# A change to a kernel

A Trainium2 kernel in raw Bass. Each change is traced through the code before it is run; then its result is given, and at the end why.

## The inputs

From the reference program:

~~~python
kernel_name = 'mk_macaron_d4_jaxref_r8_e5b5d1'
~~~

The reference program's inputs, by name, type and shape:

~~~text
L0_attn_hidden_states: float32 [1, 1024, 256]
L0_attn_Wq: float32 [128, 256]
L0_attn_Wk: float32 [32, 256]
L0_attn_Wv: float32 [32, 256]
L0_attn_Wo: float32 [256, 128]
L0_attn_v_emb0: float32 [128]
L0_attn_v_emb1: float32 [128]
L0_attn_tau: float32 []
L0_ffn_wq_gate: int32 [704, 256]
L0_ffn_s_gate: float32 [704]
L0_ffn_wq_up: int32 [704, 256]
L0_ffn_s_up: float32 [704]
L0_ffn_wq_down: int32 [256, 704]
L0_ffn_s_down: float32 [256]
L1_attn_A_log: float32 [256, 16]
L1_attn_x_proj_w: float32 [32, 256]
L1_attn_x_proj_b: float32 [32]
L1_attn_dt_proj_w: float32 [256, 256]
L1_attn_dt_proj_b: float32 [256]
L1_attn_out_proj_w: float32 [256, 256]
L1_attn_out_proj_b: float32 [256]
L1_ffn_w_router: float32 [256, 16]
L1_ffn_we1: float32 [16, 256, 128]
L1_ffn_we3: float32 [16, 256, 128]
L1_ffn_we2: float32 [16, 128, 256]
L1_ffn_ws1: float32 [256, 512]
L1_ffn_ws3: float32 [256, 512]
L1_ffn_ws2: float32 [512, 256]
L2_attn_Wq: float32 [192, 256]
L2_attn_Wk: float32 [192, 256]
L2_attn_Wv: float32 [384, 256]
L2_attn_Wb: float32 [6, 256]
L2_attn_Wa: float32 [6, 256]
L2_attn_A_log: float32 [6]
L2_attn_dt_bias: float32 [6]
L2_attn_conv_wq: float32 [192, 4]
L2_attn_conv_wk: float32 [192, 4]
L2_attn_conv_wv: float32 [384, 4]
L2_attn_Wg: float32 [384, 256]
L2_attn_norm_w: float32 [64]
L2_attn_Wo: float32 [256, 384]
L2_ffn_ln_w: float32 [256]
L2_ffn_ff_ln_w: float32 [256]
L2_ffn_wq: float32 [256, 2048]
L2_ffn_wk: float32 [256, 512]
L2_ffn_wv: float32 [256, 512]
L2_ffn_wo: float32 [2048, 256]
L2_ffn_wg: float32 [256, 16]
L2_ffn_w1: float32 [16, 256, 256]
L2_ffn_w3: float32 [16, 256, 256]
L2_ffn_w2: float32 [16, 256, 256]
L3_attn_A_l: float32 [32, 32]
L3_attn_r_l: float32 [1]
L3_attn_B_l: float32 [32, 32]
L3_attn_C_l: float32 [32, 32]
L3_ffn_Wr: float32 [256, 8]
L3_ffn_Wg: float32 [8, 256, 256]
L3_ffn_Wu: float32 [8, 256, 256]
L3_ffn_Wd: float32 [8, 256, 256]
~~~

## The kernel

This version passes the check below. Parts that the changes do not touch are left out, as marked.

~~~python
from contextlib import ExitStack
import concourse.bass as bass
import numpy as np
from concourse import mybir
F32 = mybir.dt.float32
F32R = mybir.dt.float32r
BF16 = mybir.dt.bfloat16
I32 = mybir.dt.int32
ALU = mybir.AluOpType
ACT = mybir.ActivationFunctionType
AX = mybir.AxisListType
P = 128
T = 1024
D = 256
NT = T // P
KD = D // P
HALF = 512
NH = T // HALF
# ... lines 19 to 22 left out
class Core:
    def __init__(self, nc, dram):
        self.nc, self.dram = nc, dram
        self.n = 0
        self.used = []
# ... lines 28 to 38 left out
class Stage:
    def __init__(self, core):
        self.nc, self.core = core.nc, core
        core.n += 1
        self.tag = f"_{core.n}"
        self.stack = ExitStack()
        self.sems = []
    def sb(self, name, shape, dt=F32):
        return self.stack.enter_context(self.nc.sbuf_tensor(name + self.tag, shape, dt))
    def ps(self, name, shape):
        return self.stack.enter_context(self.nc.psum_tensor(name + self.tag, shape, F32))
    def sem(self, name):
        s = self.nc.alloc_semaphore(name + self.tag)
        self.sems.append(s)
        return s
# ... lines 54 to 56 left out
        core = self.core
# ... lines 58 to 61 left out
def chain(engine, semaphore, start=0):
# ... lines 63 to 91 left out
class Norm:
    def __init__(self, s, core, kind, weight=None):
        nc = core.nc
        self.nc, self.core, self.kind = nc, core, kind
        self.base = core.acc if kind == "rms" else core.x
        self.rows = s.sb("rows", [P, NT, D]) if kind == "both" else core.xn
        self.stats = s.sb("stats", [P, NT, 6])
        self.mv = s.sb("mean_var", [P, NT, 2])
        self.sq = s.sb("mean_square", [P, NT])
        self.std = s.sb("std", [P, 2, NT])
        self.rstd = s.sb("rstd", [P, 2, NT])
        self.shift = s.sb("minus_mean", [P, 2, NT])
        (self.step, self.var_ready, self.std_ready, self.shift_ready, self.even_rows, self.odd_rows,
         self.turned) = (s.sem(n) for n in (
             "norm_step", "var_ready", "std_ready", "shift_ready", "even_rows_ready", "odd_rows_ready", "rows_turned"))
        self.weight = weight
        if weight is not None:
            self.wcol = s.sb("wcol", [P, KD])
            self.w_loaded = s.sem("norm_weight_loaded")
# ... lines 111 to 192 left out
def layernorm(core, kind="plain", weight=None):
# ... lines 194 to 196 left out
    psT = s.ps("psT", [P, NH, KD, HALF])
# ... lines 198 to 230 left out
class Router:
    def __init__(self, s, core, name, experts, top, gain, rest=0, rest_gain=0.0):
        self.nc, self.core = core.nc, core
        self.name, self.experts, self.top, self.gain, self.rest, self.rest_gain = name, experts, top, gain, rest, rest_gain
        self.wr = s.sb("w_router", [P, KD, experts])
        self.w = [s.sb(f"w_router_part{m}", [P, KD, experts], F32R) for m in range(2)]
        self.lg = s.sb("logits", [P, NT, experts])
        self.top8 = s.sb("top8", [P, NT, 8])
        self.key8 = s.sb("key8", [P, NT, 8])
        self.cut = s.sb("cut", [P, NT, experts])
        self.kept = s.sb("kept", [P, NT, experts])
        self.ex = s.sb("exps", [P, NT, experts])
        self.den = s.sb("den", [P, NT])
        self.rden = s.sb("rden", [P, NT])
        self.lgT = s.sb("logitsT", [32, T])
        self.gT = s.sb("gatesT", [32, T])
        self.restrow = s.sb("rest_rows", [max(rest, 1), T])
        (self.loaded, self.rounded, self.split, self.lgT_ps, self.lgT_sb, self.logits, self.rel, self.exps, self.gates, self.gT_ps, self.gT_sb,
         self.stored, self.step, self.rest_set, self.rest_stored) = (s.sem(n) for n in (
             "router_loaded", "router_rounded", "router_split", "logitsT_psum", "logitsT_sbuf", "logits_ready", "shifted_ready", "exps_ready",
             "gates_ready", "gatesT_psum", "gatesT_sbuf", "gates_stored", "route_step", "rest_set", "rest_stored"))
# ... lines 252 to 332 left out
def norm_ffn(core, weights, chunks, gates_per_pair, routing=None, kind="plain", norm_weight=None):
# ... lines 334 to 339 left out
    W = 3 * D
# ... lines 341 to 377 left out
    with s.block() as block:
# ... lines 379 to 551 left out
        def _(dve):
# ... lines 553 to 555 left out
            for half in range(NH):
                for k in range(KD):
                    dve.wait_ge(x_round, 2 * half + k + 1)
                    first_part = xr[0][:, k, cols(half)].bitcast(F32)
# ... lines 560 to 620 left out
def l3_attention(core):
# ... lines 622 to 626 left out
    mask = s.sb("mask", [P, KD, D])
    uw = s.sb("uw", [R, 2, D])
    att = s.sb("att", [P, KD, D])
    xatt = s.sb("xatt", [R, D])
    add = s.sb("add", [P, NT, D])
# ... lines 632 to 639 left out
    with s.block() as block:
        @block.sync
        def _(sp):
            for sb, name, sem in zip((mats, rcol, mask), ("l3_abc", "l3_r", "l3_mask"), loads):
# ... lines 644 to 664 left out
        def _(act):
            act.wait_ge(uw_ps, 1)
            nc.scalar.activation(uw[:], psU[:], ACT.Copy).then_inc(uw_sb, 1)
# ... lines 668 to 670 left out
            nc.scalar.activation(xatt[:], psZ[0:R, 0, :], ACT.Copy).then_inc(xatt_sb, 1)
        @block.vector
        def _(dve):
# ... lines 674 to 676 left out
            nc.vector.tensor_tensor(att[:], att[:], mask[:], ALU.mult).then_inc(att_ready, 1)
# ... lines 678 to 688 left out
def l1_scan(core):
    nc, s = core.nc, Stage(core)
    x, xnT, ident = core.x, core.xnT, core.ident
    N = 16
    UNITS = 2 * N
# ... lines 694 to 724 left out
    whole = lambda ap: ap.rearrange("p h n -> p (h n)")
    with s.block() as block:
# ... lines 727 to 743 left out
        def _(pe):
# ... lines 745 to 760 left out
            for u in range(UNITS):
                pe.wait_ge(hc_done, u + 1)
                for half in range(NH):
                    add = nc.tensor.matmul(psY[:, u % 2, half, :], ident[:],
                                           hc[:, u % 2, half * HALF:(half + 1) * HALF],
                                           start=u < 2, stop=u >= UNITS - 2)
                add.then_inc(y_added, 1)
# ... lines 768 to 776 left out
        def _(act):
# ... lines 778 to 808 left out
            for c in range(KD):
                for half in range(NH):
                    nc.scalar.activation(yT[:, c, half * HALF:(half + 1) * HALF], psY[:, c, half, :],
                                         ACT.Copy).then_inc(y_sb, 1)
        @block.gpsimd
        def _(pool):
            pool.wait_ge(loads["l1_bout"], 16)
            nc.gpsimd.tensor_tensor(x[:], x[:], outb[:].unsqueeze(1).to_broadcast([P, NT, D]), ALU.add).then_inc(biased, 1)
# ... lines 817 to 825 left out
        def _(dve):
            dve.wait_ge(aexp, 1)
            nc.vector.tensor_scalar(nega[:], nega[:], -1.0, None, ALU.mult).then_inc(nega_done, 1)
            for c in range(KD):
                dve.wait_ge(ln_done, c + 1)
                nc.vector.tensor_tensor(dt[:, c, :], za[:, c, :], zr[:, c, :], ALU.add).then_inc(dt_done, 1)
# ... lines 832 to 843 left out
            for u in range(UNITS):
# ... lines 845 to 851 left out
                nc.vector.tensor_tensor_scan(hs[:, c, :], whole(psP[:, c, :, :]), dbx[:, c, :], 0.0, ALU.mult,
                                             ALU.add).then_inc(scan_done, 1)
            dve.wait_ge(biased, 1)
            xb = x[:, :, :].rearrange("p (b t) d -> p b (t d)", b=4)
            for b in range(4):
                dve.wait_ge(out_ps, b + 1)
                nc.vector.tensor_tensor(xb[:, b, :], psP[:, b // 2, b % 2, :], xb[:, b, :], ALU.add)
    s.close()
class GroupAttention:
# ... lines 861 to 867 stand in the diff
        self.k0 = [s.sb(f"first_keys_part{m}", [P, 2 * P], F32R) for m in range(2)]
        self.v = s.sb("v_parts", [P, NT, P], F32R)
        self.p = s.sb("probs", [P, 4, T])
        self.pT = [s.sb(f"probsT_part{m}", [P, self.PLACES, 4, P], F32R) for m in range(2)]
        self.shift = s.sb("o_second", [dv, HALF])
        self.negmax = s.sb("neg_max", [P, self.UNITS])
        self.rowsum = s.sb("row_sum", [P, self.UNITS])
        self.rinv = s.sb("row_inverse", [P, self.UNITS])
# ... lines 876 to 904 stand in the diff
        nc = self.nc
        nc.vector.tensor_copy(self.ident16[:], self.ident[:])
        nc.vector.tensor_copy(self.mask16[:], self.mask[:]).then_inc(self.const16, 1)
        dve.sem_inc(self.kept, 1)
    def run(self, engine, groups, start, step):
# ... lines 910 to 912 left out
        with engine.Fori(0, groups - 1) as g:
            for s in range(self.UNITS):
                step(g, s, False)
        for s in range(self.UNITS):
# ... lines 917 to 922 stand in the diff
            if not self.exists(n, last):
                return
# ... lines 925 to 940 left out
        def turn(g, n, last):
            if not self.exists(n, last):
# ... lines 943 to 982 stand in the diff
        nc = self.nc
        def exp(g, n, last):
            if not self.exists(n, last):
                return
# ... lines 987 to 993 stand in the diff
                                 accum_out=self.rowsum[:, at:at + 1]).then_inc(self.exped, 1)
        def step(g, s, last):
            if s % 4 == 3 and s > 0:
                act.wait_ge(self.valued, NT * g + s // 4 + 1)
                act.wait_ge(self.kept, NT * g + s // 4 + 1)
                nc.scalar.activation(self.shift[:], self.psO[64:64 + self.dv, :], ACT.Copy).then_inc(self.shifted, 1)
            exp(g, s + 7, last)
# ... lines 1001 to 1018 stand in the diff
            if self.exists(n, last):
                pool.wait_ge(self.inverted, self.UNITS * g + n + 1)
                w, at = self.blocks(n) * P, n % self.UNITS
                self.nc.gpsimd.tensor_tensor(self.p[:, n % 4, 0:w], self.p[:, n % 4, 0:w],
                                             self.rinv[:, at:at + 1].to_broadcast([P, w]),
                                             ALU.mult).then_inc(self.scaled, 1)
            self.hooks.pool_step(pool, g, s, last)
        self.run(pool, groups, lambda: None, step)
    def dve(self, dve, groups):
        nc = self.nc
        def maximum(g, n, last):
# ... lines 1030 to 1032 left out
            scores, at = self.psS[:, n % 2, :, :].rearrange("p b w -> p (b w)"), n % self.UNITS
            nc.vector.tensor_reduce(self.negmax[:, at:at + 1], scores[:, 0:self.blocks(n) * P], AX.X, ALU.max,
# ... lines 1035 to 1038 left out
        def step(g, s, last):
            n = s + 6
            if self.exists(n, last):
                dve.wait_ge(self.exped, self.UNITS * g + n + 1)
                at = n % self.UNITS
                nc.vector.reciprocal(self.rinv[:, at:at + 1], self.rowsum[:, at:at + 1]).then_inc(self.inverted, 1)
            maximum(g, s + 8, last)
            if s % 4 == 3 and s > 0:
                dve.wait_ge(self.shifted, NT * g + s // 4 + 1)
                for half in range(2):
                    pick = lambda ap: ap.rearrange("p (k h w) -> p k h w", h=2, w=P)[:, :, half, :]
                    done = self.hooks.keep(dve, g, self.tile(s), half, pick(self.psO[0:self.dv, :]),
                                           pick(self.shift[:]))
                done.then_inc(self.kept, 1)
# ... lines 1053 to 1066 stand in the diff
        pass
    def pe_step(self, pe, g, s, last):
        pass
    def act_step(self, act, g, s, last):
        pass
    def pool_step(self, pool, g, s, last):
        pass
    def dve_step(self, dve, g, s, last):
        pass
class Splits(Hooks):
# ... lines 1077 to 1080 left out
    def setup(self, s, nc, att, v_all, dv):
        self.nc, self.att, self.v_all, self.dv = nc, att, v_all, dv
# ... lines 1083 to 1085 left out
        to, n = g + n // 32, n % 32
# ... lines 1087 to 1106 left out
    def round_values(self, to, blocks):
        self.nc.gpsimd.tensor_copy(self.att.v[:, blocks, 0:self.dv],
                                   self.v_all[:, blocks, bass.ds(to * self.dv, self.dv)]).then_inc(self.v_round, 1)
# ... lines 1110 to 1132 left out
        if last or s not in self.ROUND_AT:
# ... lines 1134 to 1139 left out
    def pool_step(self, pool, g, s, last):
# ... lines 1141 to 1144 left out
        if s == 28:
            pool.wait_ge(self.att.valued, NT * g + 7)
            self.round_values(g + 1, slice(1, NT))
        if s == 31:
            pool.wait_ge(self.att.valued, NT * g + 8)
# ... lines 1150 to 1158 left out
            self.split_values(dve, g + 1, 1, slice(0, 1))
class L2Hooks(Splits):
    PROJECT = (1, 3, 5, 7, 10, 13)
# ... lines 1162 to 1167 stand in the diff
        nc = core.nc
        self.core, self.hT, self.acc = core, core.xnT, core.acc
        self.rope = s.sb("rope", [P, 2, T])
        self.wp = s.sb("w_group", [P, KD * (D + P)])
        self.wo = s.sb("w_o_group", [P, KD, D])
        self.oT = s.sb("oT", [P, KD, P])
        self.rot = s.sb("rotated", [P, 2, 2, HALF])
# ... lines 1175 to 1188 stand in the diff
                return kind, j
        return None, None
    def unit(self, u):
        pair, half = self.PIECES[u]
        return 0 if pair is None else pair + 1, half
# ... lines 1194 to 1207 stand in the diff
    def multiply(self, out, in_, u, r):
# ... lines 1209 to 1219 stand in the diff
    def copy_raw(self, act, to, u, bank):
        if u >= 2 or not isinstance(to, int):
            act.wait_ge(self.rotated, self.UNITS * to + u - 1)
        self.nc.scalar.activation(self.raw[:, u % 2, :], bank, ACT.Copy).then_inc(self.raw_done, 1)
    def swap_halves(self, sp, to, u):
        sp.wait_ge(self.raw_done, self.UNITS * to + u + 1)
# ... lines 1226 to 1228 left out
    def add(self, pool, to, u):
        pool.wait_ge(self.rotated, self.UNITS * to + u + 1)
        self.nc.gpsimd.tensor_tensor(self.whole[:, self.slot(u), :], self.rot[:, u % 2, 0, :], self.rot[:, u % 2, 1, :],
                                     ALU.add).then_inc(self.whole_done, 1)
# ... lines 1233 to 1242 left out
    def round_piece(self, to, i):
        if self.is_keys(i):
            first, _, whole = self.key_parts(i)
# ... lines 1246 to 1253 left out
    def split_piece(self, engine, to, i):
        if self.is_keys(i):
            first, second, whole = self.key_parts(i)
            e = self.nc.vector if i == 1 else self.nc.gpsimd
            return e.tensor_tensor(second, whole, first.bitcast(F32), ALU.subtract)
        pair, half = self.PIECES[i]
        cols = slice(half * HALF, (half + 1) * HALF)
        for m in range(2):
            rows, other = slice(64 * m, 64 * m + 64), slice(64 - 64 * m, 128 - 64 * m)
            if m:
                engine.wait_ge(self.part_split, 4 * to + 2 * (1 - half) + pair + 1)
            done = self.nc.gpsimd.tensor_tensor(self.att.q[other, 2 * pair + m, cols],
                                                self.whole[rows, 2 + 2 * pair + half, :],
                                                self.att.q[rows, 2 * pair + m, cols].bitcast(F32), ALU.subtract)
            if m == 0:
                done.then_inc(self.part_split, 1)
        return done
# ... lines 1271 to 1281 stand in the diff
            last = self.nc.tensor.matmul(self.late_banks[t % 2], self.hT[:, k, t * P:(t + 1) * P], self.wv[:, k, :],
                                         start=k == 0, stop=k == KD - 1)
        last.then_inc(self.v_ps, 1)
# ... lines 1285 to 1319 stand in the diff
        super().pool_step(pool, g, s, last)
        if s == -2:
            pool.wait_ge(self.v_sb, NT)
            self.round_values(0, slice(1, NT))
            self.round_values(0, slice(0, 1))
    def dve_step(self, dve, g, s, last):
        super().dve_step(dve, g, s, last)
        self.last = last
        if s == -1:
            self.split_values(dve, 0, 0, slice(1, NT))
            self.split_values(dve, 0, 1, slice(0, 1))
        if s in self.SWAPPED_AT and not last:
            self.rotate_swapped(dve, g + 1, self.SWAPPED_AT[s])
# ... lines 1333 to 1345 stand in the diff
    G, DV = 8, 64
# ... lines 1347 to 1353 stand in the diff
    psS = att.psS
# ... lines 1355 to 1361 stand in the diff
        def _(sp):
            def load(to, tile, name, sem):
                sp.dma_start(tile[:], core.dram[name][to]).then_inc(sem, 16)
            norm.load(sp)
            load(0, hooks.wp, "l2_wgroup", hooks.wp_loaded)
            sp.dma_start(hooks.rope[:], core.dram["l2_rope"]).then_inc(rope_loaded, 16)
            sp.dma_start(att_mask[:], core.dram["l2_mask"]).then_inc(mask_loaded, 16)
            sp.dma_start(wv[:], core.dram["l2_wv"]).then_inc(wv_loaded, 16)
            load(0, hooks.wo, "l2_wo", hooks.wo_loaded)
            for u in range(hooks.UNITS):
                hooks.swap_halves(sp, 0, u)
            load(1, hooks.wp, "l2_wgroup", hooks.wp_loaded)
            with sp.Fori(0, G - 2) as g:
# ... lines 1375 to 1385 stand in the diff
            norm.pool(pool)
            for u in range(3):
                hooks.add(pool, 0, u)
            hooks.pool_split(pool, 0, 0, lambda: None)
            hooks.add(pool, 0, 3)
            hooks.pool_split(pool, 0, 2, lambda: pool.wait_ge(hooks.whole_done, 4))
            for u in (4, 5):
                hooks.add(pool, 0, u)
            for i in (3, 4, 5, hooks.FIRST_KEYS):
                hooks.pool_split(pool, 0, i, lambda: pool.wait_ge(hooks.whole_done, 6))
            att.pool(pool, G)
        @block.tensor
        def _(pe):
            norm.pe(pe, lambda half, k: psS[:, half, k, :])
            pe.wait_ge(hooks.wp_loaded, 16)
            for u in range(hooks.UNITS):
# ... lines 1402 to 1408 stand in the diff
            pe.wait_ge(att.const16, 1)
            att.pe(pe, G)
# ... lines 1411 to 1417 stand in the diff
                hooks.round_piece(0, i).then_inc(hooks.rounded, 1)
            norm.act(act)
            act.wait_ge(norm.w_loaded, 16)
            for half in range(NH):
                act.wait_ge(norm.turned, half + 1)
                nc.scalar.activation(hT[:, 0, half * HALF:(half + 1) * HALF], psS[:, half, 0, :], ACT.Copy,
# ... lines 1424 to 1431 left out
            for t in range(3):
                hooks.copy_values(act, t)
                round_piece(3 + t)
            round_piece(hooks.FIRST_KEYS)
            att.act(act, G)
        @block.vector
        def _(dve):
            norm.dve(dve)
            dve.wait_ge(norm.w_loaded, 16)
            for half in range(NH):
                dve.wait_ge(norm.turned, half + 1)
                nc.vector.tensor_scalar(hT[:, 1, half * HALF:(half + 1) * HALF], psS[:, half, 1, :],
                                        norm.wcol[:, 1:2], None, ALU.mult).then_inc(odd_ready, 1)
            dve.wait_ge(mask_loaded, 16)
# ... lines 1446 to 1458 stand in the diff
class L0Hooks(Splits):
    def __init__(self, core, s, rows):
        self.qs = s.sb("q_whole", [P, 4, T])
        self.ks = s.sb("k_whole", [P, T])
        self.oG = s.sb("o_group", [rows, 4, T])
        self.q_loaded = [s.sem(f"q_loaded{i}") for i in range(8)]
        self.k_loaded = [s.sem(f"k_loaded{i}") for i in range(2)]
        self.stored = s.sem("o_stored_plus_one")
    def whole_ready(self, act, to):
        for sem in self.k_loaded + self.q_loaded:
# ... lines 1469 to 1478 left out
    def round_piece(self, to, i):
        first, _, whole = self.parts(i)
        return self.nc.scalar.activation(first, whole, ACT.Copy)
    def split_piece(self, engine, to, i):
        first, second, whole = self.parts(i)
        if i < self.FIRST_KEYS and self.PIECES[i][0] is not None:
            first, whole = first[64:P], whole[64:P]
        e = self.nc.vector if i == 1 else self.nc.gpsimd
        return e.tensor_tensor(second, whole, first.bitcast(F32), ALU.subtract)
    def keep(self, dve, g, tile, half, first, second):
        if half == 0 and tile == GroupAttention.ORDER[0]:
            dve.wait_ge(self.stored, 16 * g + 16)
        out = self.oG[:].rearrange("p (k h) t -> p k h t", h=2)[:, :, half, tile * P:(tile + 1) * P]
        return self.nc.vector.tensor_tensor(out, first, second, ALU.add)
def l0_attention(core):
    nc, s = core.nc, Stage(core)
    x, xnT, ident = core.x, core.xnT, core.ident
    G, NB, W, H = 4, 8, 4, 16
    HN = H * NB
    KV = G * NB
# ... lines 1499 to 1505 stand in the diff
    wk = s.sb("w_k", [P, KD, KV])
    wv = s.sb("w_v", [P, KD, KV])
    wo = s.sb("w_o", [P, D])
# ... lines 1509 to 1517 left out
    oT = s.sb("oT", [HN, T])
    hooks.setup(s, nc, att, v_all, NB)
# ... lines 1520 to 1527 left out
    q_ps, q_tanh, q_scaled, k_ps, k_tanh, v_ps, v_sb = (s.sem(n) for n in (
# ... lines 1529 to 1536 left out
    with s.block() as block:
        @block.sync
        def _(sp):
# ... lines 1540 to 1551 left out
            for i in range(8):
                at = 64 * (i % 2) + F
                sp.dma_start(qs[at:at + 1, i // 2, :], irow[:]).then_inc(i_loaded[i], 16)
            sp.wait_ge(k_tanh, NH)
            for w in range(W):
                late = W - 1 - w
                sp.dma_start(k_rows[w, :, late:T], kT[:, 0:T - late]).then_inc(k_stored[w], 16)
            sp.wait_ge(q_scaled, 1)
            for w in range(W):
                late = W - 1 - w
                sp.dma_start(q_rows[w, :, late:T], qT[:, 0:T - late]).then_inc(q_stored[w], 16)
# ... lines 1563 to 1568 left out
            def load_queries(g):
                for i in range(8):
                    at = 64 * (i % 2)
                    sp.dma_start(qs[at:at + F, i // 2, :],
                                 q_rows[:, bass.ds((4 * g + i // 2) * NB, NB), :]).then_inc(q_loaded[i], 16)
            def load_keys(g):
                for i in range(2):
                    sp.dma_start(ks[64 * i:64 * i + F, :], k_rows[:, bass.ds(g * NB, NB), :]).then_inc(k_loaded[i], 16)
# ... lines 1577 to 1588 left out
            sp.wait_ge(stored, 16 * G + 16)
            sp.dma_start(oT[:], core.o_rows.rearrange("h p t -> (h p) t")).then_inc(oT_loaded, 16)
        @block.gpsimd
        def _(pool):
# ... lines 1593 to 1598 left out
            pool.wait_ge(v_sb, NT)
# ... lines 1600 to 1602 left out
        def _(pe):
# ... lines 1604 to 1622 left out
            last.then_inc(v_ps, 1)
            pe.wait_ge(v_sb, NT)
# ... lines 1625 to 1634 left out
        def _(act):
# ... lines 1636 to 1644 left out
            act.wait_ge(v_ps, 1)
            act.wait_ge(v_zero, 1)
            for t in range(NT):
                rows = P if t < NT - 1 else P - 1
                nc.scalar.activation(v_all[0:rows, t, :], att.psO[0:rows, t * KV:(t + 1) * KV], ACT.Sigmoid,
                                     scale=itau[0:rows, 0:1]).then_inc(v_sb, 1)
# ... lines 1651 to 1657 left out
        def _(dve):
# ... lines 1659 to 1672 left out
            nc.vector.memset(oT[:, 0:1], 0.0).then_inc(mixed, 1)
            dve.wait_ge(mixed, 1)
            nc.vector.tensor_scalar(o_neg[:], oT[:], -1.0, 1.0, ALU.mult, ALU.add).then_inc(mixed, 1)
# ... lines 1676 to 1678 left out
            nc.vector.scalar_tensor_tensor(oT[:], oT[:], emb[:, 1:2], o_neg[:], ALU.mult,
                                           ALU.add).then_inc(mixed, 1)
# ... lines 1681 to 1685 left out
class Delta:
    H, DK, DV = 6, 32, 64
    QK = 2 * H * DK
    V = H * DV
    CH = QK + V
    CT = CH // P
    def __init__(self, core):
        self.memory = s = Stage(core)
        H = self.H
        self.nat = s.sb("qkv", [P, NT, self.CH])
        self.beta = s.sb("beta", [P, NT, H])
        self.g = s.sb("log_decay", [P, NT, H])
        self.eg = s.sb("decay_from_start", [P, NT, H])
        self.ek = s.sb("decay_to_end", [P, NT, H])
        self.ec = s.sb("decay_of_chunk", [P, NT, H])
        self.tri = s.sb("triangles", [P, 3, P])
        self.o = s.sb("o", [P, NT, self.V])
def l2_delta_inputs(core, d):
    nc, s = core.nc, Stage(core)
    xnT, ident = core.xnT, core.ident
    H, DK, CT = d.H, d.DK, d.CT
# ... lines 1707 to 1723 left out
    ps = s.ps("ps", [P, 4, HALF])
    psT = s.ps("psT", [P, 2, HALF])
# ... lines 1726 to 1729 left out
    pad_set, const_set, proj, raw_done, conv_step, conv_done, silu_done, turned, nat_done = (s.sem(n) for n in (
# ... lines 1731 to 1737 left out
    with s.block() as block:
# ... lines 1739 to 1749 left out
        def _(pe):
            pe.wait_ge(ld["l2_wqkv"], 16)
            def project(c):
                for half in range(NH):
                    if c >= 2:
                        pe.wait_ge(raw_done, 2 * c + half - 3)
                    for k in range(KD):
                        last = nc.tensor.matmul(ps[:, c % 2 * 2 + half, :], w[:, k, c * P:(c + 1) * P],
                                                xnT[:, k, half * HALF:(half + 1) * HALF],
                                                start=k == 0, stop=k == KD - 1)
                    last.then_inc(proj, 1)
            def turn(c):
                pe.wait_ge(silu_done, c + 1)
                for half in range(NH):
# ... lines 1764 to 1769 left out
                    last.then_inc(turned, 1)
# ... lines 1771 to 1790 left out
        def _(act):
            def evacuate(c):
                if c >= 2:
                    act.wait_ge(conv_done, c - 1)
                for half in range(NH):
                    act.wait_ge(proj, 2 * c + half + 1)
                    nc.scalar.activation(raw[:, c % 2, K - 1 + half * HALF:K - 1 + (half + 1) * HALF],
                                         ps[:, c % 2 * 2 + half, :], ACT.Copy).then_inc(raw_done, 1)
# ... lines 1799 to 1801 left out
            for c in range(CT):
# ... lines 1803 to 1805 left out
                if c >= 2:
                    act.wait_ge(turned, 2 * c - 2)
# ... lines 1808 to 1823 left out
        def _(dve):
# ... lines 1825 to 1827 left out
            def convolve(c):
                dve.wait_ge(raw_done, 2 * c + 2)
# ... lines 1830 to 1839 left out
            def keep(c):
                for half in range(NH):
                    dve.wait_ge(turned, 2 * c + half + 1)
# ... lines 1843 to 1875 left out
def l2_delta_chunks(core, d):
    nc, s = core.nc, Stage(core)
    ident = core.ident
    H, DK, DV, QK = d.H, d.DK, d.DV, d.QK
# ... lines 1880 to 1897 left out
    S = s.sb("state", [DK, H, DV])
# ... lines 1899 to 1902 left out
    ps = s.ps("ps", [P, 8, HALF])
# ... lines 1904 to 2194 left out
def l2_delta_output(core, d):
    nc, s = core.nc, Stage(core)
    x, xnT, ident = core.x, core.xnT, core.ident
    H, DV, V = d.H, d.DV, d.V
    VT = V // P
    wg = s.sb("w_gate", [P, KD, V])
    wo = s.sb("w_out", [P, VT, D])
# ... lines 2202 to 2205 left out
    oT = s.sb("oT", [P, VT, T])
    ps = s.ps("ps", [P, 4, HALF])
    psT = s.ps("psT", [P, 4, HALF])
    ld = {n: s.sem(n + "_loaded") for n in ("l2_wg", "l2_norm_w", "l2_dwo")}
    gate_ps, gate_sb, step, ms_done, sqrt_done, gated, turned, oT_sb, out_ps = (s.sem(n) for n in (
# ... lines 2211 to 2284 left out
    core = Core(nc, dram)
# ... lines 2286 to 2288 left out
        core.x = sb("x_residual", [P, NT, D])
        core.xn = sb("xn", [P, NT, D])
        core.acc = sb("acc", [P, NT, D])
        core.xnT = sb("xnT", [P, KD, T])
        core.ident = sb("ident", [P, P])
        core.eps = sb("eps", [P, 2])
        core.gates = nc.dram_tensor("gate_rows", (20, T), F32, kind="Internal").ap()
        core.q_steps = nc.dram_tensor("q_steps", (4, P, T), F32, kind="Internal").ap()
        core.k_steps = nc.dram_tensor("k_steps", (4, 32, T), F32, kind="Internal").ap()
        core.o_rows = nc.dram_tensor("o_rows", (16, 8, T), F32, kind="Internal").ap()
        core.bc_rows = nc.dram_tensor("bc_rows", (32, T), F32, kind="Internal").ap()
# ... lines 2300 to 2327 left out
def ffn_chunks(w1, w3, w2):
    chunks = w1.shape[1] // P
# ... lines 2330 to 2341 left out
def layouts(a):
# ... lines 2343 to 2370 left out
    groups = []
# ... lines 2372 to 2374 left out
        groups.append(np.concatenate([c for w in (wq, wk) for c in cols(w)], axis=1))
# ... lines 2376 to 2405 left out
    mask = np.ones((P, KD, D), np.float32)
# ... lines 2407 to 2409 left out
def kernel(**inputs):
# ... lines 2411 to 2413 left out
    dram = {name: nc.dram_tensor(f"in_{name}", a.shape, mybir.dt.from_np(a.dtype), kind="ExternalInput").ap()
            for name, a in arrays.items()}
    dram["out"] = nc.dram_tensor("out", (T, D), F32, kind="ExternalOutput").ap()
# ... lines 2417 to 2419 left out
~~~

## The check

Each version is built for the chip and then run in the instruction-level simulator with its race detector on. The run must end, and the outputs must be finite and agree with the reference within bounds. A version can fail by a data race, a semaphore race, a deadlock, NaN or inf, wrong values, a read of memory that it has not written, or a refusal by the build. The simulator fills memory that was never written with NaN and refuses most reads of bytes that still belong to an earlier tile.

## Change 1, to the kernel above

~~~diff
--- before.py
+++ after.py
@@ -861,7 +861,8 @@
     UNITS = 4 * NT
     ORDER = (4, 3, 5, 2, 6, 1, 7, 0)
     PLACES = 10
-    def __init__(self, s, nc, ident, dv, mask, hooks):
+    BANKS = 3
+    def __init__(self, s, nc, ident, dv, mask, hooks, groups):
         self.nc, self.ident, self.dv, self.mask, self.hooks = nc, ident, dv, mask, hooks
         self.q = s.sb("q_parts", [P, 4, T], F32R)
         self.k = [s.sb(f"k_part{m}", [P, T], F32R) for m in range(2)]
@@ -876,29 +877,47 @@
         self.ident16 = s.sb("ident_bf16", [P, P], BF16)
         self.mask16 = s.sb("mask_bf16", [P, P], BF16)
         self.psS = s.ps("psS", [P, 2, 2, HALF])
-        self.psT = s.ps("psT", [P, 2, HALF])
+        self.psT = s.ps("psT", [P, self.BANKS, HALF])
         self.psO = s.ps("psO", [P, HALF])
         (self.const16, self.scored, self.maxed, self.exped, self.inverted, self.scaled, self.valued, self.shifted,
          self.kept) = (s.sem(n) for n in (
              "bf16_constants", "scores_done", "max_done", "exp_done", "inverse_done", "probs_scaled", "pv_done",
              "o_second_done", "o_done_plus_one"))
-        self.turned = [s.sem(f"transposed{b}") for b in range(2)]
-        self.first = [s.sem(f"first_part{b}") for b in range(2)]
-        self.emptied = [s.sem(f"second_part{b}") for b in range(2)]
-        self.listed = []
-        chunk = 0
-        for n in range(self.UNITS):
-            k = -(-self.blocks(n) // 4)
-            self.listed.append(list(range(chunk, chunk + k)))
-            chunk += k
-        self.per_group, self.per_bank = chunk, chunk // 2
-        assert chunk % 2 == 0
+        self.filled = [s.sem(f"bank{b}_filled") for b in range(self.BANKS)]
+        self.first = [s.sem(f"bank{b}_first_part") for b in range(self.BANKS)]
+        self.emptied = [s.sem(f"bank{b}_emptied") for b in range(self.BANKS)]
+        self.groups = groups
+        self.uses = []
+        for at in range(-4, self.UNITS - 4):
+            self.uses += [("chunk", at + 4, j) for j in range(-(-self.blocks(at + 4) // 4))]
+            self.uses += [(kind, at % self.UNITS, 0) for s_, kind, _ in hooks.JOBS if s_ == at % self.UNITS]
+        self.uses += [None] * (-len(self.uses) % self.BANKS)
     def tile(self, n):
         return self.ORDER[n // 4 % NT]
     def blocks(self, n):
         return self.tile(n) + 1
     def chunks(self, n):
-        return [c + self.per_group * (n // self.UNITS) for c in self.listed[n % self.UNITS]]
+        return [(n // self.UNITS, self.uses.index(("chunk", n % self.UNITS, j))) for j in range(-(-self.blocks(n) // 4))]
+    def job_use(self, s):
+        return (1 if s >= self.UNITS - 4 else 0), next(i for i, u in enumerate(self.uses) if u and u[0] != "chunk" and u[1] == s)
+    def counted(self, at, bank, kinds, first, last):
+        late = self.UNITS - 4
+        return sum(u is not None and i % self.BANKS == bank and u[0] in kinds and not (last and u[0] == "project")
+                   and not (first and u[0] != "chunk" and u[1] >= late) for i, u in enumerate(self.uses[:at]))
+    def before(self, g, use, last, kinds=("chunk", "project", "output")):
+        ahead, at = use
+        bank, period = at % self.BANKS, g + ahead
+        if isinstance(period, int) and period == 0:
+            return self.counted(at, bank, kinds, True, last)
+        whole = self.counted(len(self.uses), bank, kinds, False, False)
+        opening = self.counted(len(self.uses), bank, kinds, True, False)
+        if isinstance(period, int) and period == self.groups:
+            closing = self.counted(len(self.uses), bank, kinds, False, True)
+            jobs = tuple(k for k in kinds if k != "chunk")
+            return opening + whole * (period - 2) + closing + self.counted(at, bank, jobs, False, last)
+        return opening + whole * (period - 1) + self.counted(at, bank, kinds, False, last)
+    def bank(self, use):
+        return use[1] % self.BANKS
     def place(self, quad):
         return 0 if quad % 2 else self.PLACES - self.blocks(4 * quad)
     def constants(self, dve):
@@ -917,6 +936,10 @@
             step(groups - 1, s, True)
     def exists(self, n, last):
         return 0 <= n and not (last and n >= self.UNITS)
+    def wait_empty(self, pe, g, use, last):
+        n = self.before(g, use, last)
+        if not isinstance(n, int) or n > 0:
+            pe.wait_ge(self.emptied[self.bank(use)], n)
     def pe(self, pe, groups):
         nc = self.nc
         def scores(g, n, last):
@@ -943,40 +966,40 @@
                 return
             pe.wait_ge(self.scaled, self.UNITS * g + n + 1)
             for j, c in enumerate(self.chunks(n)):
-                if c >= 2:
-                    pe.wait_ge(self.emptied[c % 2], self.per_bank * g + c // 2)
+                self.hooks.before_turn(pe, g, c)
+                self.wait_empty(pe, g, c, last)
                 for b in range(4 * j, min(self.blocks(n), 4 * j + 4)):
-                    done = nc.tensor.transpose(self.psT[:, c % 2, (b % 4) * P:(b % 4 + 1) * P],
+                    done = nc.tensor.transpose(self.psT[:, self.bank(c), (b % 4) * P:(b % 4 + 1) * P],
                                                self.p[:, n % 4, b * P:(b + 1) * P], self.ident[:])
-                done.then_inc(self.turned[c % 2], 1)
-        def values(g, s):
+                done.then_inc(self.filled[self.bank(c)], 1)
+        def values(g, s, last):
             quad, r = s // 4, s % 4
             if s < 0 or r == 3:
                 return
             blocks = self.blocks(s)
             lo, hi = r * blocks // 3, (r + 1) * blocks // 3
             if lo == 0 and hi > 0:
-                done = self.chunks(4 * quad + 3)[-1]
-                for c in (done - 1, done):
-                    pe.wait_ge(self.emptied[c % 2], self.per_bank * g + c // 2 + 1)
+                latest = {self.bank(c): c for n in range(4 * quad, 4 * quad + 4) for c in self.chunks(n)}
+                for bank, c in latest.items():
+                    pe.wait_ge(self.emptied[bank], self.before(g, c, last) + 1)
                 pe.wait_ge(self.kept, NT * g + quad + 1)
             for i in range(lo, hi):
                 b = blocks - 1 - i
                 self.hooks.before_values(pe, g, quad, b)
                 for m in range(2):
-                    last = nc.tensor.matmul(
+                    done = nc.tensor.matmul(
                         self.psO[:], self.v[:, b, :],
                         self.pT[m][:, self.place(quad) + b, :, :].rearrange("p h w -> p (h w)"),
                         start=i == 0 and m == 0, stop=i == blocks - 1 and m == 1)
             if r == 2:
-                last.then_inc(self.valued, 1)
+                done.then_inc(self.valued, 1)
         def start():
             scores(0, 0, False)
             scores(0, 1, False)
         def step(g, s, last):
             scores(g, s + 8, last)
             turn(g, s + 4, last)
-            values(g, s)
+            values(g, s, last)
             self.hooks.pe_step(pe, g, s, last)
         self.run(pe, groups, start, step)
     def act(self, act, groups):
@@ -987,7 +1010,7 @@
             act.wait_ge(self.maxed, self.UNITS * g + n + 1)
             if n >= 4:
                 c = self.chunks(n - 4)[-1]
-                act.wait_ge(self.turned[c % 2], self.per_bank * g + c // 2 + 1)
+                act.wait_ge(self.filled[self.bank(c)], self.before(g, c, last) + 1)
             w, at = self.blocks(n) * P, n % self.UNITS
             scores = self.psS[:, n % 2, :, :].rearrange("p b w -> p (b w)")
             nc.scalar.activation(self.p[:, n % 4, 0:w], scores[:, 0:w], ACT.Exp, bias=self.negmax[:, at:at + 1],
@@ -1001,18 +1024,18 @@
             n = s + 4
             if self.exists(n, last):
                 for j, c in enumerate(self.chunks(n)):
-                    act.wait_ge(self.turned[c % 2], self.per_bank * g + c // 2 + 1)
+                    act.wait_ge(self.filled[self.bank(c)], self.before(g, c, last) + 1)
                     if n >= 8:
                         act.wait_ge(self.valued, NT * g + n // 4 - 1)
                     out, in_ = self.piece(0, n, j, c)
-                    nc.scalar.activation(out, in_, ACT.Copy).then_inc(self.first[c % 2], 1)
+                    nc.scalar.activation(out, in_, ACT.Copy).then_inc(self.first[self.bank(c)], 1)
             self.hooks.act_step(act, g, s, last)
         self.run(act, groups, lambda: exp(0, 0, False), step)
     def piece(self, m, n, j, c):
         b, e = 4 * j, min(self.blocks(n), 4 * j + 4)
         at = self.place(n // 4)
         return (self.pT[m][:, at + b:at + e, n % 4, :],
-                self.psT[:, c % 2, 0:(e - b) * P].rearrange("p (b w) -> p b w", w=P))
+                self.psT[:, self.bank(c), 0:(e - b) * P].rearrange("p (b w) -> p b w", w=P))
     def pool(self, pool, groups):
         def step(g, s, last):
             n = s + 6
@@ -1053,14 +1076,17 @@
             n = s + 4
             if self.exists(n, last):
                 for j, c in enumerate(self.chunks(n)):
-                    dve.wait_ge(self.first[c % 2], self.per_bank * g + c // 2 + 1)
+                    dve.wait_ge(self.first[self.bank(c)], self.before(g, c, last, ("chunk",)) + 1)
                     out, in_ = self.piece(1, n, j, c)
                     first, _ = self.piece(0, n, j, c)
                     nc.vector.tensor_tensor(out, in_, first.bitcast(F32), ALU.subtract).then_inc(
-                        self.emptied[c % 2], 1)
+                        self.emptied[self.bank(c)], 1)
             self.hooks.dve_step(dve, g, s, last)
         self.run(dve, groups, start, step)
 class Hooks:
+    JOBS = ()
+    def before_turn(self, pe, g, use):
+        pass
     def before_scores(self, pe, g, n):
         pass
     def before_values(self, pe, g, quad, b):
@@ -1162,6 +1188,7 @@
     OUTPUT = (4, 8, 12, 16, 20, 24, 28, 31)
     JOBS = sorted([(s, "project", u) for u, s in enumerate(PROJECT)] + [(s, "output", q) for q, s in enumerate(OUTPUT)])
     UNITS = len(PROJECT)
+    VALUES_AT = {-6: (3, 4), -5: (5, 6), -4: (7,)}
     SWAPPED_AT = {s + 2: u for u, s in enumerate(PROJECT)}
     ADD_AT = {s + 3: u for u, s in enumerate(PROJECT)}
     def __init__(self, core, s):
@@ -1175,14 +1202,16 @@
         self.raw = s.sb("qk_raw", [P, 2, HALF])
         self.swap = s.sb("qk_swapped", [P, 2, HALF])
         self.whole = s.sb("qk_whole", [P, 6, HALF])
-        self.share = s.ps("share", [P, HALF])
-        (self.wp_loaded, self.wo_loaded, self.share_ps, self.share_read, self.raw_done, self.rotated,
+        (self.wp_loaded, self.wo_loaded, self.first_ps, self.first_read, self.raw_done, self.rotated,
          self.whole_done) = (s.sem(n) for n in (
-             "w_group_loaded", "w_o_loaded", "share_psum", "share_read", "raw_copied", "rotated", "qk_whole_done"))
+             "w_group_loaded", "w_o_loaded", "first_projections_psum", "first_projections_read", "raw_copied",
+             "rotated", "qk_whole_done"))
         self.swap_loaded = [s.sem(f"swap_loaded{i}") for i in range(2)]
-    def jobs_before(self, g, s, last):
-        jobs = [j for j in self.JOBS if not last or j[1] == "output"]
-        return self.UNITS + len(self.JOBS) * g + sum(j[0] < s for j in jobs)
+    def share(self, s):
+        return self.att.psT[:, self.att.bank(self.att.job_use(s)), :]
+    def wait_filled(self, engine, g, s, last):
+        use = self.att.job_use(s)
+        engine.wait_ge(self.att.filled[self.att.bank(use)], self.att.before(g, use, last) + 1)
     def job(self, s, last):
         for at, kind, j in self.JOBS:
             if at == s and not (last and kind == "project"):
@@ -1194,14 +1223,14 @@
     def slot(self, u):
         which, half = self.unit(u)
         return 2 * which + half
-    def project(self, u, out):
+    def project(self, u, out, done_sem):
         which, half = self.unit(u)
         at, step = (KD * D, P) if which == 0 else ((which - 1) * P, D)
         for k in range(KD):
             w = at + k * step
             done = self.nc.tensor.matmul(out, self.wp[:, w:w + P], self.hT[:, k, half * HALF:(half + 1) * HALF],
                                          start=k == 0, stop=k == KD - 1)
-        done.then_inc(self.share_ps, 1)
+        done.then_inc(done_sem, 1)
     def table(self, u, r):
         half = self.unit(u)[1]
         return self.rope[:, r, half * HALF:(half + 1) * HALF]
@@ -1209,11 +1238,11 @@
         if self.unit(u)[0] == 0:
             return self.nc.vector.tensor_tensor(out, in_, self.table(u, r), ALU.mult)
         return self.nc.vector.scalar_tensor_tensor(out, in_, 0.125, self.table(u, r), ALU.mult, ALU.mult)
-    def rotate(self, dve, to, u, bank):
+    def rotate(self, dve, to, u, bank, read_sem):
         if u >= 2 or not isinstance(to, int):
             dve.wait_ge(self.whole_done, self.UNITS * to + u - 1)
         dve.wait_ge(self.raw_done, self.UNITS * to + u + 1)
-        self.multiply(self.rot[:, u % 2, 0, :], bank, u, 0).then_inc(self.share_read, 1)
+        self.multiply(self.rot[:, u % 2, 0, :], bank, u, 0).then_inc(read_sem, 1)
     def rotate_swapped(self, dve, to, u):
         dve.wait_ge(self.swap_loaded[u % 2], 64 * (self.UNITS // 2 * to + u // 2 + 1))
         self.multiply(self.rot[:, u % 2, 1, :], self.swap[:, u % 2, :], u, 1).then_inc(self.rotated, 1)
@@ -1271,11 +1300,14 @@
     def keep(self, dve, g, tile, half, first, second):
         if half == 0:
             q = GroupAttention.ORDER.index(tile)
-            dve.wait_ge(self.share_ps, self.jobs_before(g, self.OUTPUT[q - 1] + 1 if q else 0, self.last))
+            if q:
+                self.wait_filled(dve, g, self.OUTPUT[q - 1], self.last)
+            elif not isinstance(g, int) or g:
+                self.wait_filled(dve, g - 1, self.OUTPUT[-1], False)
         return self.nc.vector.tensor_tensor(self.oT[64 * half:64 * half + 64, :, :], first, second, ALU.add)
     def project_values(self, pe, t):
         if t < 2:
-            pe.wait_ge(self.share_read, self.UNITS - 1 + t)
+            pe.wait_ge(self.first_read, self.UNITS - 1 + t)
         else:
             pe.wait_ge(self.v_sb, t - 1)
         for k in range(KD):
@@ -1285,35 +1317,41 @@
     def copy_values(self, act, t):
         act.wait_ge(self.v_ps, t + 1)
         self.nc.scalar.activation(self.v_all[:, t, :], self.late_banks[t % 2], ACT.Copy).then_inc(self.v_sb, 1)
+    def before_turn(self, pe, g, use):
+        last_bank = self.att.bank(use) == self.att.BANKS - 1
+        if last_bank and isinstance(g, int) and g + use[0] == 0 and self.att.before(g, use, False) == 0:
+            pe.wait_ge(self.v_sb, NT - 1)
     def pe_step(self, pe, g, s, last):
-        if -6 <= s < -1:
-            self.project_values(pe, s + 9)
+        for t in self.VALUES_AT.get(s, ()):
+            self.project_values(pe, t)
         if s == -1:
             pe.wait_ge(self.v_sb, NT)
         kind, j = self.job(s, last)
         if kind is None or s < 0:
             return
-        pe.wait_ge(self.share_read, self.jobs_before(g, s, last))
+        use = self.att.job_use(s)
+        filled = self.att.filled[self.att.bank(use)]
+        self.att.wait_empty(pe, g, use, last)
         if kind == "project":
             if j == 0:
                 pe.wait_ge(self.wp_loaded, 16 * g + 32)
-            self.project(j, self.share[:])
+            self.project(j, self.share(s), filled)
             return
         if j == 0:
             pe.wait_ge(self.wo_loaded, 16 * g + 16)
         pe.wait_ge(self.att.kept, NT * g + j + 2)
         for k in range(KD):
-            done = self.nc.tensor.matmul(self.share[:, 0:D], self.oT[:, k, :], self.wo[:, k, :], start=k == 0,
+            done = self.nc.tensor.matmul(self.share(s)[:, 0:D], self.oT[:, k, :], self.wo[:, k, :], start=k == 0,
                                          stop=k == KD - 1)
-        done.then_inc(self.share_ps, 1)
+        done.then_inc(filled, 1)
     def act_step(self, act, g, s, last):
         super().act_step(act, g, s, last)
-        if -6 <= s < -1:
-            self.copy_values(act, s + 9)
+        for t in self.VALUES_AT.get(s, ()):
+            self.copy_values(act, t)
         kind, u = self.job(s, last)
         if kind == "project" and s >= 0:
-            act.wait_ge(self.share_ps, self.jobs_before(g, s, last) + 1)
-            self.copy_raw(act, g + 1, u, self.share[:])
+            self.wait_filled(act, g, s, last)
+            self.copy_raw(act, g + 1, u, self.share(s))
     def pool_step(self, pool, g, s, last):
         if s in self.ADD_AT and not last:
             self.add(pool, g + 1, self.ADD_AT[s])
@@ -1333,13 +1371,14 @@
         kind, j = self.job(s, last)
         if kind is None or s < 0:
             return
+        emptied = self.att.emptied[self.att.bank(self.att.job_use(s))]
         if kind == "project":
-            self.rotate(dve, g + 1, j, self.share[:])
+            self.rotate(dve, g + 1, j, self.share(s), emptied)
             return
-        dve.wait_ge(self.share_ps, self.jobs_before(g, s, last) + 1)
+        self.wait_filled(dve, g, s, last)
         t = GroupAttention.ORDER[j]
-        self.nc.vector.tensor_tensor(self.acc[:, t, :], self.share[:, 0:D], self.acc[:, t, :],
-                                     ALU.add).then_inc(self.share_read, 1)
+        self.nc.vector.tensor_tensor(self.acc[:, t, :], self.share(s)[:, 0:D], self.acc[:, t, :],
+                                     ALU.add).then_inc(emptied, 1)
 def l2_attention(core):
     nc, s = core.nc, Stage(core)
     x, hT, acc, ident = core.x, core.xnT, core.acc, core.ident
@@ -1347,7 +1386,7 @@
     norm = Norm(s, core, "both", "l2_ln_w")
     att_mask = s.sb("causal_mask", [P, P])
     hooks = L2Hooks(core, s)
-    att = GroupAttention(s, nc, ident, DV, att_mask, hooks)
+    att = GroupAttention(s, nc, ident, DV, att_mask, hooks, G)
     wv = s.sb("w_v", [P, KD, G * DV])
     v_all = s.sb("v_all", [P, NT, G * DV])
     hooks.setup(s, nc, att, v_all, DV)
@@ -1355,7 +1394,7 @@
     mask_loaded, rope_loaded, wv_loaded, v_ps, v_sb = (s.sem(n) for n in (
         "mask_loaded", "rope_loaded", "w_v_loaded", "v_psum", "v_sbuf"))
     even_ready, odd_ready = s.sem("hT_even_ready"), s.sem("hT_odd_ready")
-    hooks.late_banks, hooks.wv, hooks.v_ps, hooks.v_sb = (hooks.share[:], att.psO[:]), wv, v_ps, v_sb
+    hooks.late_banks, hooks.wv, hooks.v_ps, hooks.v_sb = (att.psT[:, att.BANKS - 1, :], att.psO[:]), wv, v_ps, v_sb
     unit_banks = [psS[:, u // 2, u % 2, :] for u in range(4)] + list(hooks.late_banks)
     with s.block() as block:
         @block.sync
@@ -1375,11 +1414,11 @@
                 for u in range(hooks.UNITS):
                     hooks.swap_halves(sp, g + 1, u)
                 load(g + 2, hooks.wp, "l2_wgroup", hooks.wp_loaded)
-                sp.wait_ge(hooks.share_ps, hooks.jobs_before(g + 1, 0, False))
+                hooks.wait_filled(sp, g, hooks.OUTPUT[-1], False)
                 load(g + 1, hooks.wo, "l2_wo", hooks.wo_loaded)
             for u in range(hooks.UNITS):
                 hooks.swap_halves(sp, G - 1, u)
-            sp.wait_ge(hooks.share_ps, hooks.jobs_before(G - 1, 0, True))
+            hooks.wait_filled(sp, G - 2, hooks.OUTPUT[-1], False)
             load(G - 1, hooks.wo, "l2_wo", hooks.wo_loaded)
         @block.gpsimd
         def _(pool):
@@ -1402,7 +1441,7 @@
                 if u == 0:
                     pe.wait_ge(even_ready, NH)
                     pe.wait_ge(odd_ready, NH)
-                hooks.project(u, unit_banks[u])
+                hooks.project(u, unit_banks[u], hooks.first_ps)
             pe.wait_ge(wv_loaded, 16)
             for t in range(3):
                 hooks.project_values(pe, t)
@@ -1411,7 +1450,7 @@
         @block.scalar
         def _(act):
             def raw(u):
-                act.wait_ge(hooks.share_ps, u + 1)
+                act.wait_ge(hooks.first_ps, u + 1)
                 hooks.copy_raw(act, 0, u, unit_banks[u])
             def round_piece(i):
                 act.wait_ge(hooks.whole_done, min(i, hooks.UNITS - 1) + 1)
@@ -1446,13 +1485,14 @@
             att.constants(dve)
             dve.wait_ge(rope_loaded, 16)
             for u in range(hooks.UNITS):
-                hooks.rotate(dve, 0, u, unit_banks[u])
+                hooks.rotate(dve, 0, u, unit_banks[u], hooks.first_read)
                 if u:
                     hooks.rotate_swapped(dve, 0, u - 1)
             hooks.split_first_keys(dve, 0)
             hooks.rotate_swapped(dve, 0, hooks.UNITS - 1)
             att.dve(dve, G)
-            dve.wait_ge(hooks.share_read, hooks.jobs_before(G - 1, T, True))
+            final = att.job_use(hooks.OUTPUT[-1])
+            dve.wait_ge(att.emptied[att.bank(final)], att.before(G - 1, final, True) + 1)
             nc.vector.scalar_tensor_tensor(x[:].rearrange("p t d -> p (t d)"), acc[:].rearrange("p t d -> p (t d)"),
                                            0.5, x[:].rearrange("p t d -> p (t d)"), ALU.mult, ALU.add)
     s.close()
@@ -1499,7 +1539,7 @@
     att_mask = s.sb("causal_mask", [P, P])
     F = NB * W
     hooks = L0Hooks(core, s, NB)
-    att = GroupAttention(s, nc, ident, NB, att_mask, hooks)
+    att = GroupAttention(s, nc, ident, NB, att_mask, hooks, G)
     qs, ks, oG, q_loaded, k_loaded, stored = (
         hooks.qs, hooks.ks, hooks.oG, hooks.q_loaded, hooks.k_loaded, hooks.stored)
     wq = s.sb("w_q", [P, KD, HN])
~~~

### Trace

1. The diff, hunk by hunk:
   - `GroupAttention`: `BANKS = 3`, new argument `groups`.
   - `psT` goes from 2 banks to 3. `turned/first/emptied` become three each of `filled/first/emptied`. A list `uses` and the counters `chunks, job_use, counted, before, bank` replace the chunk numbers.
   - `wait_empty`, then `turn`, `values`, `exp`, `act`, `piece` and `dve` use the new counts.
   - `Hooks` gains `JOBS = ()` and `before_turn`.
   - `L2Hooks`: PSUM `share` is removed, and jobs use `psT` banks. `share_ps/share_read` split into `first_ps/first_read` and the bank semaphores. `VALUES_AT` is added.
   - `keep`, `pe_step`, `act_step`, `dve_step`, the SP waits and the final DVE wait are rewritten.
   - Both constructors pass `G`.

2. PSUM space. In L2, `psS` has 4 banks, `psT` 3 and `psO` 1, so 8, the limit. The old total was 4+2+1+`share` = 8. In L0 the same three tensors go from 7 to 8. Whether L0 allocates another bank is in omitted lines. The printed lines use `att.psO` for its values, and no other PSUM tensor is visible.

3. The list in L2. Blocks per quad are 5,4,6,3,7,2,8,1, so chunks per unit are 2,1,2,1,2,1,2,1, giving 48. The 14 jobs make 62, padded to 63. Opening entries: units 0: idx 0,1; output 28: idx 2; unit 1: 3,4; unit 2: 5,6; unit 3: 7,8; output 31: idx 9; unit 4: 10; unit 5: 11; project 1: 12. PE issues `turn(g, s + 4, last)` and later `pe_step`, so step 28 issues next-period idx 0,1 then idx 2, and step 31 issues 7,8 then 9. That matches the list. L0 has 48 entries, 16 per bank.

4. Do the counts hold over the periods? Period 0 omits idx 2 (bank 2) and idx 9 (bank 0). `opening + whole * (period - 1) + counted` at symbolic g=0 gives counted minus the bank's late jobs. For idx 10 and above both late jobs lie behind, so it is exact. Period 1 gives opening + counted, exact. For the last group, period G-1 drops projects through `last`. Period G adds `closing` and counts only jobs: output 28 has none before it on bank 2, output 31 none before it on bank 0. These are correct.

5. Which waits at loop g=0 refer to indices below 10 with ahead 0? `exp` at s=0 has n=7 and waits for unit 3, idx 8, bank 2: -1 + 2 (idx 2,5) + 1 = 2, truly idx 5 and 8. It is exact. `values` at s=0 takes latest {bank 0: idx 6, bank 1: idx 7, bank 2: idx 8}. Bank 0: -1 + 2 + 1 = 2, but idx 0,3,6 need 3. That wait is one short.

6. Does the short wait let PE read `pT[1]` of unit 2, block 4, too early? The same group of waits demands bank 1 at 3, the increment of idx 7, and bank 2 at 2, that of idx 8. Both are DVE subtractions queued after idx 6. The skill's PSUM page calls the VectorE queue strict FIFO. The VectorE page's warning concerns a read with no semaphore between; here PE does wait on a later DVE completion. The kernel also leans on this form in `constants`: two copies, only the second increments `const16`, and PE uses both. The weakness is covered by idx 7 and 8. The first copy needs no separate check, as each DVE subtraction waited on `first`.

7. `keep`, quad 0 at g=0 in the loop: `wait_filled(dve, g - 1, ...)` gives -1 + 3 + 1 = 3 on bank 0, already met by idx 6, and no earlier output exists to protect. At g=1 it is opening + 0 + 3 + 1, the step 31 output. In the last group the integer G-2 is used, giving period G-1. For q=7, `OUTPUT[6]`=28 is filled in period g+1 before DVE step 31. The bound on `oT` holds. `self.last` was set at the preceding steps.

8. Who increments what? `filled` only by PE. `first` only by ACT. `emptied` only by DVE: subtraction, `rotate` and the output add. `rotate` waits `raw_done`, so ACT's `copy_raw` read is complete before DVE touches or frees the bank. No bank is read by ACT and DVE together, and, past the preamble and each bank's first use, PE rewrites a `psT` bank only after `emptied`.

9. Can the bank rotation deadlock? A step holds at most 2 chunks and 1 job, so entry i-3 belongs to an earlier step. Middle trip: step 1 project idx 12 waits idx 9, added by DVE in the prior step 31. Step 31: idx 7,8,9 wait idx 4,5,6, emptied at DVE steps 29 and 30. Period wrap: idx 0 waits idx 60, whose distance is only 2 because idx 62 is a pad; idx 61 is unit 31 at step 27, idx 60 is an earlier step, and step 28 asks for it. DVE step s-1 needs PE work of step s-1 at most, and ACT's `exp` there needs transposes of older steps. Output 31 waits `kept` at NT*g+9, made by DVE `keep` at step 31, which precedes DVE's own wait on that output. There is no cycle.

10. The preamble. `late_banks` is now (`psT` bank 2, `psO`). `project_values` t=0 waits `first_read` 5, unit 4 on bank 2; t=1 waits 6, unit 5 on `psO`. Step -6: t=3,4 wait `v_sb` 2 and 3, already made by ACT's first three copies. Step -5: t=5,6 wait 4 and 5, from ACT step -6. Step -4: t=7 waits 6. Chunks idx 0,1,3,4 avoid bank 2. The first bank-2 chunk is idx 5 at step -2; `before` is 0 and `before_turn` waits `v_sb` 7, covering t=6. `psO` is held until `pe.wait_ge(self.v_sb, NT)` at s=-1. ACT copies t=6 in step -5, before PE asks.

11. Are the first projections still counted? `project(u, unit_banks[u], hooks.first_ps)` increments, and ACT waits `first_ps` u+1. The bank semaphores start at 0, as `before` assumes.

12. SP reload of `wo`: `wait_filled(sp, g, 31)` waits opening + whole*g + 4 on bank 0, after the last output matmul of group g. The final one uses G-2. PE's `wo_loaded` wait for the next group comes at step 4. These close.

13. The final DVE sum reads all of `acc`, while its wait covers only `emptied[0]` for output 31. Are adds on the other banks complete? That add is the last one in the DVE queue, and the wait is a real semaphore wait on it. By the FIFO and pipe rule of step 6, all earlier adds have ended.

14. Flags: job matmuls start with `start=k == 0`, and transposes never accumulate. Sharing a bank in sequence is safe, since no accumulation group remains open across uses. Operands are PSUM for PE, ACT and DVE only.

15. Weighing: the riskiest new access is PE's `values` at group 0, quad 0, whose bank 0 wait is one low. The waits on banks 1 and 2 for idx 7 and 8 close it. Remaining doubts are L0's omitted PSUM lines and the intermediate `whole * (period - 1)` being negative at g=0, though its final values are positive. The forecast is a pass.

Verdict before the run: it passes the check (chance of passing: 85 in 100).

### Result

The version passed the check. It also gave the right result on a Trainium2 chip.

## Why change 1 passed

A near version failed with a data race:

~~~text
RaceCondition: Single-core race (core 0)
READ(acc) without proper synchronization with prior op WRITE(acc) which is DVE instruction #2378, but this READ is only synchronized with DVE instructions through #2377.
Prior Instruction I-11615 : DVE TensorTensor wait:S[bank0_filled_10]>=165 out=[dt.float32@acc_set:[[2048, 128], [1, 256]]] in=[dt.float32@psT_10_set:[[1536, 128], [1, 256]], dt.float32@acc_set:[[2048, 128], [1, 256]]] op=AluOpType.add  update:S[bank0_emptied_10]++1
[cut]
~~~

From that version to this one:

~~~diff
--- before.py
+++ after.py
@@ -1492,4 +1492,6 @@
             hooks.rotate_swapped(dve, 0, hooks.UNITS - 1)
             att.dve(dve, G)
+            final = att.job_use(hooks.OUTPUT[-1])
+            dve.wait_ge(att.emptied[att.bank(final)], att.before(G - 1, final, True) + 1)
             nc.vector.scalar_tensor_tensor(x[:].rearrange("p t d -> p (t d)"), acc[:].rearrange("p t d -> p (t d)"),
                                            0.5, x[:].rearrange("p t d -> p (t d)"), ALU.mult, ALU.add)
~~~

The likeliest place to break is the last DVE instruction of `l2_attention`. It reads all of `acc`, while the DVE instruction just before it, the group 7 `OUTPUT[-1]` add, writes a slice of `acc`. The version waits first: `dve.wait_ge(att.emptied[att.bank(final)], att.before(G - 1, final, True) + 1)`.

That use is index 9, bank 0. The count is opening 20 + 6 × 21 + closing 18 (projects 12, 15 and 21 absent) + 0 + 1 = 165. It equals the `bank0_filled_10` wait in the message, and the add itself makes the 165th `emptied` increment.

The near version lacks the two `final` lines. Its message names the prior DVE TensorTensor that writes `acc` and updates `bank0_emptied_10`, #2378, and says the READ(acc) is synchronized only through #2377. The reading instruction is not printed; it is likely the closing `scalar_tensor_tensor`, the only thing the lines guard.

The deciding rule comes from the message, and the VectorE page agrees: queue order and the DRAIN do not make a same-engine read-after-write safe; a semaphore wait does. The near version on a chip: not run.

The trace in hindsight. The forecast was right. Step 13 decided it: it asked whether `acc` is complete, and closed on the semaphore wait for the last add. Step 15 named another access as riskiest, the bank 0 wait in `values`. Its count in step 5 holds on recount: -1 + 2 + 1 = 2 where index 6 needs 3, covered by indices 7 and 8.

Step 14's "transposes never accumulate" rests on a guess: the PSUM page says so only for 1- and 2-byte elements, and `p` is fp32. Step 2 rested on left-out L0 lines. The pass settles both L0's bank space and the low wait for the checker, and this version also gave the right result on a chip.

To carry over. When a change replaces one completion semaphore by several per-bank ones, check that a same-engine DVE read after the last write still follows a wait on the increment of that write or of a later DVE compute instruction, with the count recomputed, or an explicit drain; FIFO order alone does not cover it.
